# A change to a kernel

A Trainium2 kernel in raw Bass. Each change is traced through the code before it is run; then its result is given, and at the end why.

## The inputs

From the reference program:

~~~python
kernel_name = 'mk_xattn_ffn_d1_seqx_r8_4ef74f'
~~~

The reference program's inputs, by name, type and shape:

~~~text
x: float32 [32, 128, 128]
ctx_1024: float32 [32, 128, 128]
mask_BxS2_bf1: bool [32, 128]
L0_xattn_Wq: float32 [128, 128]
L0_xattn_Wkv: float32 [256, 128]
L0_xattn_Wc: float32 [128, 128]
L0_ffn_router_w: float32 [8, 128]
L0_ffn_w1: float32 [8, 512, 128]
L0_ffn_b1: float32 [8, 512]
L0_ffn_w2: float32 [8, 128, 512]
L0_ffn_b2: float32 [8, 128]
~~~

## The kernel

This version passes the check below. Parts that the changes do not touch are left out, as marked.

~~~python
import math
from contextlib import ExitStack
import concourse.bass as bass
from concourse import mybir
F32 = mybir.dt.float32
BF16 = mybir.dt.bfloat16
U8 = mybir.dt.uint8
I32 = mybir.dt.int32
U32 = mybir.dt.uint32
ALU = mybir.AluOpType
ACT = mybir.ActivationFunctionType
AX = mybir.AxisListType
P = 128
BATCH, SEQ, D = 32, 128, 128
HEADS = 16
HD = D // HEADS
PAIRS = HEADS // 2
GB = 4
GROUPS = BATCH // GB
GT = GB * SEQ
EPS = 1e-5
EXPERTS, FF = 8, 512
FC = FF // P
HALF = P // 2
SLOT = 2 * HD
SIDE_ROW = 6 * SLOT
SHIFT_ROW = SIDE_ROW + 3
ROWS = SIDE_ROW + 6
Q_PARTS = (0, 0, 1, 1, 0, 2)
K_PARTS = (0, 1, 0, 1, 2, 0)
SLOTS = 8
SIDE = 6
PART_DMAS = len(Q_PARTS)
UNITS = HEADS // 4
LAG = 3
LAST_SLOT = BATCH + LAG + 1
ROUND = BATCH // GB
RR = 3
ROUTE_AT = 2 * GB + 1
SENDS = {1: 1, 2: 2, 3: 3, 4: 2}
SENDS_LAST = {0: 3, 1: 3, 2: 2}
RING = 3
TOKENS = BATCH * SEQ
TOPK = 2
REGION = TOKENS + P
ROW = D + 2
TILES = TOKENS * TOPK // P + EXPERTS - 1
FIRST_ROUNDS = 6
FIRST_BATCHES = FIRST_ROUNDS * GB
FIRST = FIRST_BATCHES * SEQ * TOPK // P - EXPERTS
REST = TILES - FIRST
OLD_TILES = FIRST + EXPERTS + 7
FIRST_GROUPS = FIRST_BATCHES // GB
FOUND_AT = OLD_TILES + 3
TRING = 12
WRING = 6
AHEAD = 2
BULK = 8
PADS_AT = 24
LAST_SENDS_AT = 8
DROPPED = 2 * TOKENS + 1
VW = 16
WIDE = D + EXPERTS
XT_AT = GB + 1
PROJ = P
GAP_STEP = 13
PICKED_STEP = 12
RANKS_STEP = 14
ROUTE_STEPS = 20
PAD_CONSTS = 5
FIRST_STEPS = 20
PADS_STEP = FIRST_STEPS + 2
TABLE_STEPS = FIRST_STEPS + 30
def bf16_parts(value):
    import numpy as np
    rest, parts = np.float32(value), []
    for _ in range(3):
        bits = np.array(rest, np.float32).view(np.uint32)
        top = np.array((int(bits) & 0xFFFF0000), np.uint32).view(np.float32)
        parts.append(float(top))
        rest = np.float32(rest - top)
    return parts
def xattn_ffn(nc, x, ctx_t, mask, mask_t, wq_t, wkv_t, wc_t, router_t, w1_t, b1, w2_t, b2, out):
    stack = ExitStack()
    with stack:
        def sb(name, shape, dt=F32):
            return stack.enter_context(nc.sbuf_tensor(name, shape, dt))
        def ps(name, shape, dt=F32):
            return stack.enter_context(nc.psum_tensor(name, shape, dt))
        def sem(name):
            return stack.enter_context(nc.semaphore(name))
        xw = sb("xw", [P, BATCH, WIDE])
        xs = xw[:, :, 0:D]
        logits = xw[:, :, D:WIDE]
        x_t = sb("x_t", [P, GT])
        mask_rows8 = sb("mask_rows8", [GROUPS, GT], U8)
        mask_rows = sb("mask_rows", [GROUPS, GT], BF16)
        mask_cols8 = sb("mask_cols8", [P, BATCH], U8)
        mask_cols = sb("mask_cols", [P, BATCH])
        wq_sb = sb("wq_sb", [P, D])
        wq_c = sb("wq_c", [P, D])
        centre = sb("centre", [P, P])
        wkv_sb = sb("wkv_sb", [P, 2 * D])
        wc_wide = sb("wc_wide", [P, WIDE])
        ident_wide = sb("ident_wide", [P, WIDE])
        wc_sb, ident = wc_wide[:, 0:D], ident_wide[:, 0:P]
        ident_b = sb("ident_b", [P, P], BF16)
        ctx_sb = [sb(f"ctx{i}", [P, GT]) for i in range(RING)]
        kmask = [sb(f"kmask{i}", [P, GT], BF16) for i in range(RING)]
        kmask8 = [sb(f"kmask8_{i}", [P, GT], U8) for i in range(2)]
        ctx_m = [sb(f"ctx_m{i}", [P, GT]) for i in range(2)]
        stats, stats2 = (sb(name, [P, BATCH, 6]) for name in ("stats", "stats2"))
        rstd, var_eps, qscale, mean_diff, moment_sum, diff_sq = (
            sb(name, [P, BATCH]) for name in ("rstd", "var_eps", "qscale", "mean_diff", "moment_sum", "diff_sq"))
        moments2 = sb("moments2", [P, BATCH, 2])
        rstd2, var_eps2, offset = (sb(name, [P, BATCH]) for name in ("rstd2", "var_eps2", "offset"))
        minus_half = sb("minus_half", [P, 1])
        euler = sb("euler", [P, 1])
        zero = sb("zero", [P, 1])
        xq = sb("xq", [P, GB, D])
        xq_t = sb("xq_t", [P, GT])
        qpart = [sb(f"qpart{i}", [P, GT], BF16) for i in range(3)]
        kpart = [sb(f"kpart{i}", [P, GT], BF16) for i in range(3)]
        krest, qrest = sb("krest", [P, GT]), sb("qrest", [P, GT])
        SW = PAIRS * GT // 2
        stacks = sb("stacks", [P, 2 * RING * SW])
        kstack = [stacks[:, (2 * i) * SW:(2 * i + 1) * SW].bitcast(BF16).rearrange("p (i t) -> p i t", i=PAIRS)
                  for i in range(RING)]
        qstack = [stacks[:, (2 * i + 1) * SW:(2 * i + 2) * SW].bitcast(BF16).rearrange("p (i t) -> p i t", i=PAIRS)
                  for i in range(RING)]
        shift = [sb(f"shift{i}", [P, 2 * 4 * PAIRS]) for i in range(2)]
        shift4 = [t[:].rearrange("p (h r i) -> p h r i", h=2, r=4) for t in shift]
        shift_high = [t[:].bitcast(BF16).rearrange("p (c two) -> p c two", two=2)[:, :, 1] for t in shift]
        high4 = [t.rearrange("p (h r i) -> p h r i", h=2, r=4) for t in shift_high]
        shift_t = [sb(f"shift_t{i}", [2 * 4 * PAIRS, SEQ], BF16) for i in range(2)]
        probs = [sb(f"probs{i}", [P, HEADS * SEQ]) for i in range(2)]
        key_terms, query_terms = (t[0:GROUPS, :].bitcast(BF16)[:, 0:SLOTS * GT].rearrange("g (s t) -> g s t", s=SLOTS)
                                  for t in probs)
        values = [sb(f"values{i}", [P, GB, HEADS, 2 * VW]) for i in range(2)]
        values_at = [t[:].rearrange("p b (i h) c -> p (b i) (h c)", h=2).rearrange("p x (f w) -> p x f w", w=VW)[:, :, 0:4:3, :]
                     for t in values]
        denom = sb("denom", [P, HEADS])
        attn_t = sb("attn_t", [P, 2, SEQ])
        y = sb("y", [P, HEADS, HD])
        y_t = sb("y_t", [P, SEQ])
        router_sb = sb("router_sb", [P, EXPERTS])
        w1_ring = [sb(f"w1_ring{i}", [P, FF]) for i in range(WRING)]
        w2_sb = sb("w2_sb", [P, EXPERTS, FC, D])
        b1_cols = sb("b1_cols", [P, EXPERTS * FC])
        b2_sb = sb("b2_sb", [P, EXPERTS * D])
        wait_taker = sb("wait_taker", [P, 1])
        iota_i = sb("iota_i", [P, EXPERTS], I32)
        place_i = sb("place_i", [P, TOPK, BATCH], I32)
        first_row_i = sb("first_row_i", [P, EXPERTS], I32)
        tile_lim_i = sb("tile_lim_i", [1, 2 * TOKENS // P], I32)
        tile_no_i = sb("tile_no_i", [1, FIRST], I32)
        before = sb("before", [P, P], BF16)
        ones_b = sb("ones_b", [P, P], BF16)
        rows_out = [sb(f"rows_out{i}", [P, GB, TOPK, ROW]) for i in range(RR)]
        masked, tmp8 = ([sb(f"{name}{i}", [P, GB, EXPERTS]) for i in range(RR)] for name in ("masked", "tmp8"))
        chosen = [sb(f"chosen{i}", [P, TOPK, GB, EXPERTS]) for i in range(RR)]
        top = [[sb(f"top{k}_{i}", [P, GB]) for i in range(RR)] for k in range(TOPK)]
        index, gap, scaled_gap, ratio = ([sb(f"{name}{i}", [P, GB]) for i in range(RR)] for name in ("index", "gap", "scaled_gap", "ratio"))
        row_f = [sb(f"row_f{i}", [P, TOPK, GB]) for i in range(RR)]
        row_i = [sb(f"row_i{i}", [P, TOPK, GB], U32) for i in range(RR)]
        picked = sb("picked", [P, BATCH, EXPERTS], BF16)
        round_sum = sb("round_sum", [P, EXPERTS])
        carry = sb("carry", [P, ROUND + 1, EXPERTS], BF16)
        iota8, first_row, last_row = (sb(name, [P, EXPERTS]) for name in ("iota8", "first_row", "last_row"))
        last_row_i = sb("last_row_i", [1, EXPERTS], I32)
        pad_row = sb("pad_row", [P, ROW])
        y_out = [sb(f"y_out{i}", [P, D]) for i in range(TRING)]
        def carve(region):
            at = [0]
            def take(words):
                at[0] += words
                assert at[0] <= region.shape[1], (at[0], region.shape)
                return region[:, at[0] - words:at[0]]
            return take
        take = carve(stacks[:])
        found = [take(BATCH * D).rearrange("p (b d) -> p b d", b=BATCH) for _ in range(TOPK)]
        assert 2 * BATCH * D == 4 * SW
        xg = [take(ROW) for _ in range(TRING)]
        lone = carve(take(2 * TOKENS // P + FIRST + 2 * TILES + 8 * EXPERTS + 2 * EXPERTS * (TOKENS // P) + 12 * EXPERTS + 1
                          + 2 * max(FIRST * EXPERTS, REST * 2 * EXPERTS) + 2 * FIRST)[0:1])
        tile_lim, tile_no = lone(2 * TOKENS // P), lone(FIRST)
        expert_of, start_of = (lone(TILES).bitcast(I32) for _ in range(2))
        count, done, earlier, ceil_new = (lone(EXPERTS) for _ in range(4))
        floor_ceil = lone(2 * EXPERTS).rearrange("p (e k) -> p e k", k=2)
        ends = [lone(2 * EXPERTS) for _ in range(2)]
        steps_at = lone(2 * EXPERTS)
        tiles_of = lone(2 * EXPERTS)
        first_at = lone(2 * EXPERTS + 1)
        over = lone(2 * EXPERTS * (TOKENS // P)).rearrange("p (e k j) -> p e k j", e=EXPERTS, k=2)
        passed, passed2 = (lone(max(FIRST * EXPERTS, REST * 2 * EXPERTS)) for _ in range(2))
        expert_f, start_f = lone(FIRST), lone(FIRST)
        flat = [probs[i][:] for i in range(2)]
        xg_t = [flat[i][:, 0:P] for i in range(2)]
        biased = [flat[i][:, P:P + FF] for i in range(2)]
        hidden = [flat[i][:, P + FF:P + 2 * FF] for i in range(2)]
        y_sum = [flat[i][:, P + 2 * FF:2 * P + 2 * FF] for i in range(2)]
        smax = [ps(f"smax{i}", [P, 4, SEQ]) for i in range(2)]
        sexp = [ps(f"sexp{i}", [P, 4, SEQ]) for i in range(2)]
        prep = ps("prep", [P, GT])
        tail = ps("tail", [P, GT])
        heads = ps("heads", [P, GT])
        feed = ps("feed", [P, GT])
        shift_ps = prep[:].bitcast(BF16)[0:2 * 4 * PAIRS, 6 * SEQ:7 * SEQ]
        heads_ps = heads[:, 0:2 * SEQ].rearrange("p (h c) -> p h c", c=VW)
        first_total_ps, total_ps = feed[:, GT - EXPERTS:GT], tail[:, GT - EXPERTS:GT]
        rank_ps = [(tail if r == ROUND - 1 else feed)[:, 0:GB * EXPERTS] for r in range(ROUND)]
        proj_ps = prep[:, PROJ:PROJ + WIDE]
        up_ps = [smax[i][:].rearrange("p i q -> p (i q)") for i in range(2)]
        down_ps = [sexp[i][:].rearrange("p i q -> p (i q)")[:, 0:D] for i in range(2)]
        xg_ps = [prep[:, 0:P], heads[:, 0:P]]
        key_terms_d = nc.dram_tensor("key_terms_d", [GROUPS, 2, SLOTS, GT], BF16, kind="Internal").ap()
        query_terms_d = nc.dram_tensor("query_terms_d", [GROUPS, 2, SLOTS, GT], BF16, kind="Internal").ap()
        mask_d = nc.dram_tensor("mask_d", [GROUPS, GT], BF16, kind="Internal").ap()
        dispatch_d = nc.dram_tensor("dispatch_d", [EXPERTS * REGION + P, ROW], F32, kind="Internal").ap()
        result_d = nc.dram_tensor("result_d", [TOPK * TOKENS, D], F32, kind="Internal").ap()
        masks_loaded = sem("masks_loaded")
        x_loaded = [sem(f"x_loaded{i}") for i in range(4)]
        kv_loaded = sem("kv_loaded")
        q_weights_loaded = sem("q_weights_loaded")
        out_weights_loaded = sem("out_weights_loaded")
        router_loaded = sem("router_loaded")
        xt_turned = sem("xt_turned")
        xt_copied = sem("xt_copied")
        router_centred = sem("router_centred")
        router_set = sem("router_set")
        router_through = sem("router_through")
        wide_set = sem("wide_set")
        mask_prep = sem("mask_prep")
        mask_stored = sem("mask_stored")
        kmask_cast = sem("kmask_cast")
        terms_stored = sem("terms_stored")
        ctx_loaded = [sem(f"ctx_loaded{i}") for i in range(RING)]
        terms_loaded = sem("terms_loaded")
        k_loaded = sem("k_loaded")
        q_loaded = sem("q_loaded")
        shift_loaded = [sem(f"shift_loaded{i}") for i in range(2)]
        ident_zero = sem("ident_zero")
        ident_made = sem("ident_made")
        pow_set = sem("pow_set")
        iotas_made = sem("iotas_made")
        before_set = sem("before_set")
        ranks_set = sem("ranks_set")
        cleared = sem("cleared")
        shift_cleared = sem("shift_cleared")
        terms_cleared = sem("terms_cleared")
        centre_set = sem("centre_set")
        wq_centred = sem("wq_centred")
        wq_copied = sem("wq_copied")
        values_zero = sem("values_zero")
        values_set = sem("values_set")
        ln_stats = sem("ln_stats")
        ln_moments = sem("ln_moments")
        ln_var = sem("ln_var")
        ln_rstd = sem("ln_rstd")
        ln_scale = sem("ln_scale")
        ctx_masked = sem("ctx_masked")
        xq_ready = sem("xq_ready")
        xqt_done = sem("xqt_done")
        xqt_copied = sem("xqt_copied")
# ... lines 265 to 285 left out
        resid_done = sem("resid_done")
        ln2_stats = sem("ln2_stats")
        ln2_moments = sem("ln2_moments")
# ... lines 289 to 326 left out
        LN_PARTS = ((0, GB), (GB, 2 * GB), (2 * GB, 4 * GB), (4 * GB, BATCH))
        MASK_STEPS = 8
        def ctx_ready(eng, g):
            eng.wait_ge(ctx_loaded[g % RING], 32 * (g // RING + 1))
        def stack_ready(eng, g):
            eng.wait_ge(terms_loaded, 32 * (g + 1))
            eng.wait_ge(k_loaded, 16 * PART_DMAS * (g + 1))
            eng.wait_ge(q_loaded, 16 * PART_DMAS * (g + 1))
        def routed(eng, r, n):
            eng.wait_ge(route_steps[r % RR], ROUTE_STEPS * (r // RR) + n)
        def batches(r):
            return slice(GB * r, GB * (r + 1))
        def rows_gone(eng, r):
            eng.wait_ge(rows_sent[r % RR], 16 * TOPK * GB * (r // RR + 1))
        def feeding(s, lag):
            g, off = divmod(s + lag, GB)
            return g if off == 0 and 2 <= g < GROUPS else None
        def turning(s):
            g, off = divmod(s - XT_AT, GB)
            return g if off == 0 and 0 <= g < GROUPS else None
        def routing(s, lag):
            r, off = divmod(s - ROUTE_AT - lag, GB)
            return r if off == 0 and 0 <= r < ROUND - 1 else None
        def bulk_at(t):
            return t % BULK == 0 if t < FIRST else (t - FIRST) % BULK == 0
        def in_bulk(t):
            return (t if t < FIRST else t - FIRST) % BULK
        def ring_count(t, r):
            return 16 * ((t - r) // TRING + 1)
        def table_values(engine, row, t, high):
            return nc.values_load_multi_w_load_instructions(row[0:1, t:min(t + BULK, FIRST if t < FIRST else TILES)], engines=(engine,),
                                                            min_val=0, max_val=high,
                                                            skip_runtime_bounds_check_because="counts of at most TOKENS rows bound it")[1]
# ... lines 360 to 366 left out
            def load_ctx(g):
                sp.dma_start(ctx_sb[g % RING][:], ctx_t[:, g * GT:(g + 1) * GT]).then_inc(ctx_loaded[g % RING], 16)
                to, of = (kmask8[g], mask) if g < 2 else (kmask[g % RING], mask_d)
                sp.dma_start(to[:], of[g:g + 1, :].to_broadcast([P, GT])).then_inc(ctx_loaded[g % RING], 16)
# ... lines 371 to 388 left out
            def load_shift(n):
                sp.wait_ge(shift_copied, n + 1)
                rows = qstack[n // GB % RING][SIDE::2 * SLOTS]
                sp.dma_start(rows[:, :, n % GB * SEQ:(n % GB + 1) * SEQ], shift_t[n % 2][:]).then_inc(shift_loaded[n % 2], 16)
# ... lines 393 to 450 left out
            def load_tile(t, r, at):
                if t >= TRING:
                    sp.wait_ge(y_sent[r], ring_count(t - TRING, r))
                sp.dma_start(xg[r], dispatch_d[bass.ds(at, P), :]).then_inc(xg_loaded[r], 16)
            def load_w1(t, r, e):
                if t >= WRING:
                    sp.wait_ge(up_done, t - WRING + 1)
                sp.dma_start(w1_ring[r][:], w1_t.rearrange("p e f -> p (e f)")[:, bass.ds(e * FF, FF)]).then_inc(w1_loaded[r], 16)
            def store_pad(at):
                sp.dma_start(dispatch_d[bass.ds(at, P), :], pad_row[:]).then_inc(pads_sent, 16)
# ... lines 461 to 488 left out
            def store_out(g):
                part = slice(GB * g, GB * (g + 1))
                sp.wait_ge(found_added, 2 * (g + 1))
                sp.dma_start(out[:, part, :], xs[:, part, :]).then_inc(out_stored, 16)
# ... lines 493 to 504 left out
        def _(pool):
# ... lines 506 to 516 left out
            def clear_stack(i):
                nc.gpsimd.memset(stacks[:, 2 * i * SW:2 * (i + 1) * SW].bitcast(U32), 0).then_inc(cleared, 1)
            def mask_ctx(g):
                ctx_ready(pool, g)
                pool.wait_ge(kmask_cast, min(g, 1) + 1)
                if g >= 2:
                    pool.wait_ge(k_done, g - 1)
                nc.gpsimd.tensor_tensor(ctx_m[g % 2][:], ctx_sb[g % RING][:], kmask[g % RING][:], ALU.mult).then_inc(ctx_masked, 1)
# ... lines 525 to 540 left out
            def split_low(g, rest, parts, split):
                pool.wait_ge(split, 4 * g + 3)
                nc.gpsimd.tensor_tensor(parts[2][:], rest[:], parts[1][:], ALU.subtract).then_inc(split, 1)
# ... lines 544 to 590 left out
            def place_rows(r):
                if r >= RR:
                    rows_gone(pool, r - RR)
                for k in range(TOPK):
                    nc.gpsimd.tensor_copy(rows_out[r % RR][:, :, k, D + 1].bitcast(I32), place_i[:, k, batches(r)]).then_inc(rows_placed, 1)
            def copy_rows(r):
                pool.wait_ge(rows_normed, GB * (r + 1))
                rows = rows_out[r % RR]
                nc.gpsimd.tensor_copy(rows[:, :, 1, 0:D], rows[:, :, 0, 0:D]).then_inc(rows_copied, 1)
            def scale_gap(r):
                routed(pool, r, GAP_STEP)
                pool.wait_ge(ln2_rstd, r + 1)
                nc.gpsimd.tensor_tensor(scaled_gap[r % RR][:], gap[r % RR][:], rstd2[:, batches(r)], ALU.mult).then_inc(gap_scaled, 1)
            def share_ratio(r):
                pool.wait_ge(gap_scaled, r + 1)
                nc.gpsimd.tensor_tensor(ratio[r % RR][:], euler[:].to_broadcast([P, GB]), scaled_gap[r % RR][:], ALU.pow).then_inc(ratio_done, 1)
            def send_ready(r):
                routed(pool, r, ROUTE_STEPS)
                pool.wait_ge(rows_placed, TOPK * (r + 1))
                pool.wait_ge(rows_normed, GB * (r + 1))
                pool.wait_ge(rows_copied, r + 1)
            def send_row(r, n):
                k, b = divmod(n, GB)
                nc.gpsimd.indirect_dma_start(
                    out=dispatch_d, out_offset=bass.IndirectOffsetOnAxis(ap=row_i[r % RR][:, k, b:b + 1], axis=0),
                    in_=rows_out[r % RR][:, b, k, :], in_offset=None).then_inc(rows_sent[r % RR], 16)
            def pace(s, u):
                if s < BATCH:
                    pool.wait_ge(max_taken, UNITS * s + u)
                elif s - LAG < BATCH:
                    pool.wait_ge(exp_done, UNITS * (s - LAG) + u)
            sent = [0] * ROUND
            def send_next(r):
                if sent[r] == 0:
                    send_ready(r)
                send_row(r, sent[r])
                sent[r] += 1
            for s in range(LAST_SLOT + 1):
                if 0 < s <= BATCH:
                    split_shift(s - 1)
# ... lines 631 to 660 left out
                for lag, count in SENDS.items():
                    r = routing(s, 3 + lag)
                    if r is not None and r < FIRST_ROUNDS - 1:
                        for _ in range(count):
# ... lines 665 to 667 left out
                            send_next(r)
                if s - LAST_SLOT + len(SENDS_LAST) > 0:
                    for _ in range(SENDS_LAST[s - LAST_SLOT + len(SENDS_LAST) - 1]):
                        send_next(FIRST_ROUNDS - 1)
                r = routing(s, 3)
# ... lines 673 to 680 left out
            def between(t):
                n, off = divmod(t - LAST_SENDS_AT, 3)
                if off == 0 and 0 <= n < TOPK * GB:
                    send_next(ROUND - 1)
# ... lines 685 to 698 left out
        def _(act):
# ... lines 700 to 703 left out
            def split_k(g, bank):
                act.wait_ge(k_done, g + 1)
                if g:
                    act.wait_ge(k_loaded, 16 * PART_DMAS * g)
                nc.scalar.activation(kpart[0][:], bank[:], ACT.Copy).then_inc(k_split, 1)
            def split_k_rest(g):
                act.wait_ge(k_split, 4 * g + 2)
                nc.scalar.activation(kpart[1][:], krest[:], ACT.Copy).then_inc(k_split, 1)
            def copy_xqt(g, bank):
                act.wait_ge(xqt_done, g + 1)
                if g:
                    act.wait_ge(q_done, g)
                nc.scalar.activation(xq_t[:], bank[:], ACT.Copy).then_inc(xqt_copied, 1)
            def split_q(g, bank):
                act.wait_ge(q_done, g + 1)
                if g:
                    act.wait_ge(q_loaded, 16 * PART_DMAS * g)
                nc.scalar.activation(qpart[0][:], bank[:], ACT.Copy).then_inc(q_split, 1)
            def split_q_rest(g):
                act.wait_ge(q_split, 4 * g + 2)
                nc.scalar.activation(qpart[1][:], qrest[:], ACT.Copy).then_inc(q_split, 1)
# ... lines 725 to 738 left out
            def copy_xt(g):
                act.wait_ge(xt_turned, g + 1)
                if g:
                    act.wait_ge(proj_done, GB * g)
                nc.scalar.activation(x_t[:], heads[:], ACT.Copy).then_inc(xt_copied, 1)
            def copy_attn(n):
                act.wait_ge(attn_done, n + 1)
                if n:
                    act.wait_ge(heads_done, n)
                nc.scalar.activation(attn_t[:].rearrange("p c q -> p (c q)"), tail[:, 0:2 * SEQ], ACT.Copy).then_inc(attn_copied, 1)
# ... lines 749 to 755 left out
            def copy_yt(n):
                act.wait_ge(yt_done, n + 1)
                if n:
                    act.wait_ge(proj_done, n)
                nc.scalar.activation(y_t[:], prep[:, 0:SEQ], ACT.Copy).then_inc(yt_copied, 1)
            def residual(n):
                act.wait_ge(proj_done, n + 1)
                nc.scalar.activation(xw[:, n, :], proj_ps, ACT.Copy).then_inc(resid_done, 1)
# ... lines 764 to 771 left out
            def share_ratio(r):
                act.wait_ge(gap_scaled, r + 1)
                nc.scalar.activation(ratio[r % RR][:], scaled_gap[r % RR][:], ACT.Exp).then_inc(ratio_done, 1)
            def copy_rows(r):
                act.wait_ge(rows_normed, GB * (r + 1))
                rows = rows_out[r % RR]
                nc.scalar.activation(rows[:, :, 1, 0:D], rows[:, :, 0, 0:D], ACT.Copy).then_inc(rows_copied, 1)
# ... lines 779 to 789 left out
            split_q_rest(1)
            for s in range(LAST_SLOT + 1):
                e, a, p = s - LAG, s - LAG - 1, s - LAG - 2
                if 0 <= e < BATCH:
                    exp(e, 0)
# ... lines 795 to 847 left out
            def copy_xg(t, i):
                act.wait_ge(xg_turned, t + 1)
                nc.scalar.activation(xg_t[i], xg_ps[i], ACT.Copy).then_inc(xg_copied, 1)
            def gelu(t, i):
                act.wait_ge(bias_added, t + 1)
                nc.scalar.activation(hidden[i], biased[i], ACT.Gelu).then_inc(gelu_done, 1)
            def gate_y(t, i, r):
                act.wait_ge(y_summed, t + 1)
                nc.scalar.activation(y_out[r][:], y_sum[i], ACT.Copy, scale=xg[r][:, D:D + 1]).then_inc(y_gated, 1)
# ... lines 857 to 876 left out
        def _(pe):
            def project_k(g, bank):
                pe.wait_ge(ctx_masked, g + 1)
                nc.tensor.matmul(bank[:], wkv_sb[:, 0:D], ctx_m[g % 2][:], start=True, stop=True).then_inc(k_done, 1)
            def turn_xq(g, bank):
                pe.wait_ge(xq_ready, g + 1)
                for b in range(GB):
                    last = nc.tensor.transpose(bank[:, b * SEQ:(b + 1) * SEQ], xq[:, b, :], ident[:])
                last.then_inc(xqt_done, 1)
            def project_q(g, bank):
                pe.wait_ge(xqt_copied, g + 1)
                nc.tensor.matmul(bank[:], wq_c[:], xq_t[:], start=True, stop=True).then_inc(q_done, 1)
# ... lines 889 to 940 left out
            def turn_x(g, n):
                pe.wait_ge(y_ready, n)
                for b in range(GB):
                    last = nc.tensor.transpose(heads[:, b * SEQ:(b + 1) * SEQ], xs[:, GB * g + b, :], ident)
                last.then_inc(xt_turned, 1)
# ... lines 946 to 952 left out
            def turn_y(n):
                pe.wait_ge(y_ready, n + 1)
                if n:
                    pe.wait_ge(resid_done, n)
                nc.tensor.transpose(prep[:, 0:SEQ], y[:].rearrange("p h d -> p (h d)"), ident[:]).then_inc(yt_done, 1)
            def project_y(n):
                pe.wait_ge(yt_copied, n + 1)
                pe.wait_ge(shift_copied, min(n + LAG + 2, BATCH))
                pe.wait_ge(xt_copied, n // GB + 1)
                nc.tensor.matmul(proj_ps, x_t[:, n % GB * SEQ:(n % GB + 1) * SEQ], ident_wide[:], start=True, stop=False)
                nc.tensor.matmul(proj_ps, y_t[:], wc_wide[:], start=False, stop=True).then_inc(proj_done, 1)
# ... lines 964 to 980 left out
            def route_outputs():
                pe.wait_ge(router_set, 2)
                nc.tensor.matmul(heads[:, 0:EXPERTS], y_t[:], ident_wide[:, D:WIDE], start=True, stop=True).then_inc(router_through, 1)
# ... lines 984 to 993 left out
            project_q(1, heads)
            for s in range(LAST_SLOT + 1):
                m, e = s if s < BATCH else None, s - LAG if 0 <= s - LAG < BATCH else None
                a, p = s - LAG - 1, s - LAG - 2
                if m is not None and m % GB == 0:
                    stack_ready(pe, m // GB)
# ... lines 1000 to 1062 left out
            def turn_tile(t, i, r, first=False):
                pe.wait_ge(xg_loaded[r], ring_count(t, r))
                if not first:
                    pe.wait_ge(xg_copied, t)
                nc.tensor.transpose(xg_ps[i], xg[r][:, 0:D], ident[:]).then_inc(xg_turned, 1)
# ... lines 1068 to 1110 left out
        def _(dve):
# ... lines 1112 to 1116 left out
            def row_stats(first, end):
                for n in range(first, end):
                    nc.vector.bn_stats(stats[:, n, :], xs[:, n, :]).then_inc(ln_stats, 1)
            def row_moments(part):
                at = slice(*LN_PARTS[part])
                dve.wait_ge(ln_stats, at.stop)
                nc.vector.tensor_tensor(mean_diff[:, at], stats[:, at, 1], stats[:, at, 4], ALU.subtract).then_inc(ln_moments, 1)
                nc.vector.tensor_tensor(moment_sum[:, at], stats[:, at, 2], stats[:, at, 5], ALU.add).then_inc(ln_moments, 1)
                dve.wait_ge(ln_moments, 4 * part + 2)
                nc.vector.scalar_tensor_tensor(out=diff_sq[:, at], in0=mean_diff[:, at], scalar=0.25, in1=mean_diff[:, at],
                                               op0=ALU.mult, op1=ALU.mult).then_inc(ln_moments, 1)
                nc.vector.tensor_scalar(moment_sum[:, at], moment_sum[:, at], 1.0 / D, EPS,
                                        ALU.mult, ALU.add).then_inc(ln_moments, 1)
                dve.wait_ge(ln_moments, 4 * part + 4)
                nc.vector.tensor_tensor(var_eps[:, at], moment_sum[:, at], diff_sq[:, at], ALU.add).then_inc(ln_var, 1)
            def split_rest(g, bank, rest, parts, split):
                dve.wait_ge(split, 4 * g + 1)
                nc.vector.tensor_tensor(rest[:], bank[:], parts[0][:], ALU.subtract).then_inc(split, 1)
# ... lines 1135 to 1143 left out
            def normalise(n):
# ... lines 1145 to 1149 left out
                nc.vector.tensor_tensor(y[:], heads_ps[:, :, 0:HD],
                                        denom[:].rearrange("p (h o) -> p h o", o=1).to_broadcast([P, HEADS, HD]),
                                        ALU.mult).then_inc(y_ready, 1)
            def row_stats2(n):
                dve.wait_ge(resid_done, n + 1)
                nc.vector.bn_stats(stats2[:, n, :], xs[:, n, :]).then_inc(ln2_stats, 1)
            def row_moments2(n):
                dve.wait_ge(ln2_stats, n + 1)
                nc.vector.bn_aggr(moments2[:, n, :], stats2[:, n, :]).then_inc(ln2_moments, 1)
            def row_var2(r):
                at = batches(r)
                dve.wait_ge(ln2_moments, at.stop)
                nc.vector.tensor_scalar(moments2[:, at, 0], moments2[:, at, 0], -1.0, None, ALU.mult).then_inc(ln2_minus, 1)
                nc.vector.tensor_scalar(var_eps2[:, at], moments2[:, at, 1], EPS, None, ALU.add).then_inc(ln2_var, 1)
            def ids():
                return iota8[:].rearrange("p (o e) -> p o e", o=1).to_broadcast([P, GB, EXPERTS])
            def wide(t, r):
                return t[r % RR][:].rearrange("p (b o) -> p b o", o=1).to_broadcast([P, GB, EXPERTS])
            def top_of(r, k):
                i, src = r % RR, (logits[:, batches(r), :], masked[r % RR][:])[k]
                if k:
                    routed(dve, r, 6)
                else:
                    dve.wait_ge(resid_done, GB * (r + 1))
                nc.vector.tensor_reduce(top[k][i][:], src, AX.X, ALU.max).then_inc(route_steps[i], 1)
            def mark_equal(r, k):
                i, src = r % RR, (logits[:, batches(r), :], masked[r % RR][:])[k]
                routed(dve, r, (1, 7)[k])
                nc.vector.tensor_tensor(tmp8[i][:], src, wide(top[k], r), ALU.is_equal).then_inc(route_steps[i], 1)
            def mark_number(r, k):
                i = r % RR
                routed(dve, r, (2, 8)[k])
                nc.vector.scalar_tensor_tensor(out=tmp8[i][:], in0=tmp8[i][:], scalar=-float(EXPERTS), in1=ids(),
                                               op0=ALU.mult, op1=ALU.add).then_inc(route_steps[i], 1)
            def first_number(r, k):
                i = r % RR
                routed(dve, r, (3, 9)[k])
                nc.vector.tensor_reduce(index[i][:], tmp8[i][:], AX.X, ALU.min).then_inc(route_steps[i], 1)
            def choose(r, k):
                i = r % RR
                routed(dve, r, (4, 10)[k])
                nc.vector.scalar_tensor_tensor(out=chosen[i][:, k], in0=ids(), scalar=-float(EXPERTS), in1=wide(index, r),
                                               op0=ALU.add, op1=ALU.is_equal).then_inc(route_steps[i], 1)
            def mask_first(r):
                i = r % RR
                routed(dve, r, 5)
                nc.vector.scalar_tensor_tensor(out=masked[i][:], in0=chosen[i][:, 0], scalar=-3.0e38, in1=logits[:, batches(r), :],
                                               op0=ALU.mult, op1=ALU.add).then_inc(route_steps[i], 1)
            def pick(r):
                routed(dve, r, PICKED_STEP - 1)
                nc.vector.tensor_tensor(picked[:, batches(r), :], chosen[r % RR][:, 0], chosen[r % RR][:, 1],
                                        ALU.add).then_inc(route_steps[r % RR], 1)
            def top_gap(r):
                routed(dve, r, 7)
                nc.vector.tensor_tensor(gap[r % RR][:], top[1][r % RR][:], top[0][r % RR][:], ALU.subtract).then_inc(route_steps[r % RR], 1)
            def sum_round(r):
                routed(dve, r, PICKED_STEP)
                nc.vector.tensor_reduce(round_sum[:], picked[:, batches(r), :].rearrange("p b e -> p e b"), AX.X,
                                        ALU.add).then_inc(summed, 1)
            def carry_on(r):
                dve.wait_ge(summed, r + 1)
                if r:
                    dve.wait_ge(carried, r)
                nc.vector.tensor_tensor(carry[:, r + 1, :], carry[:, r, :], round_sum[:], ALU.add).then_inc(carried, 1)
# ... lines 1214 to 1225 left out
            def row_numbers(r):
                i = r % RR
                routed(dve, r, RANKS_STEP + 1)
                nc.vector.tensor_reduce(row_f[i][:].rearrange("p k b -> p (k b)"), chosen[i][:].rearrange("p k b e -> p (k b) e"), AX.X,
                                        ALU.add).then_inc(route_steps[i], 1)
            def row_indices(r):
                i = r % RR
                routed(dve, r, RANKS_STEP + 2)
                nc.vector.tensor_copy(row_i[i][:], row_f[i][:]).then_inc(route_steps[i], 1)
            def share_sum(r):
                i = r % RR
                dve.wait_ge(ratio_done, r + 1)
                nc.vector.tensor_scalar(index[i][:], ratio[i][:], 1.0, None, ALU.add).then_inc(route_steps[i], 1)
            def share_first(r):
                i = r % RR
                if r >= RR:
                    rows_gone(dve, r - RR)
                routed(dve, r, ROUTE_STEPS - 2)
                nc.vector.reciprocal(rows_out[i][:, :, 0, D], index[i][:]).then_inc(route_steps[i], 1)
            def share_second(r):
                i = r % RR
                routed(dve, r, ROUTE_STEPS - 1)
                nc.vector.tensor_tensor(rows_out[i][:, :, 1, D], rows_out[i][:, :, 0, D], ratio[i][:], ALU.mult).then_inc(route_steps[i], 1)
            steps = [0]
            def step(ins):
                steps[0] += 1
                ins.then_inc(mask_prep, 1)
            def cast_kmask(g):
                ctx_ready(dve, g)
                nc.vector.tensor_copy(kmask[g][:], kmask8[g][:]).then_inc(kmask_cast, 1)
            dve.wait_ge(x_loaded[0], 16)
            row_stats(0, GB)
            row_moments(0)
            cast_kmask(0)
            dve.wait_ge(masks_loaded, 32)
            step(nc.vector.tensor_copy(mask_rows[:], mask_rows8[:]))
            step(nc.vector.tensor_scalar(mask_cols[:], mask_cols8[:], float(HD) ** -0.5, None, ALU.mult))
            dve.wait_ge(mask_prep, 1)
            dve.wait_ge(terms_cleared, 3)
            for s in range(3):
                step(nc.vector.tensor_scalar(key_terms[:, 2 * s + 1, :], mask_rows[:], -neg[s], neg[s], ALU.mult, ALU.add))
                step(nc.vector.tensor_copy(query_terms[:, 2 * s + 1, :], mask_rows[:]))
            assert steps[0] == MASK_STEPS
            cast_kmask(1)
            split_rest(0, feed, krest, kpart, k_split)
            dve.wait_ge(x_loaded[1], 16)
            row_stats(GB, 2 * GB)
            row_moments(1)
            split_rest(0, prep, qrest, qpart, q_split)
            split_rest(1, tail, krest, kpart, k_split)
            consts = [0]
            def const(ins):
                consts[0] += 1
                ins.then_inc(consts_made, 1)
                dve.wait_ge(consts_made, consts[0])
            table = [0]
            def link(ins):
                table[0] += 1
                ins.then_inc(table_steps, 1)
                dve.wait_ge(table_steps, table[0])
            def spread(t, n):
                return t.rearrange("p (e o) -> p e o", o=1).to_broadcast([1, t.shape[1], n])
            def by_tile(t, n):
                return t.rearrange("p (o e) -> p o e", o=1).to_broadcast([1, n, t.shape[1]])
            def first(t):
                return t[:, 0:FIRST * EXPERTS].rearrange("p (t e) -> p t e", e=EXPERTS)
            def rest(t):
                return t[:, 0:REST * 2 * EXPERTS].rearrange("p (t e) -> p t e", e=2 * EXPERTS)
            def hop(n, by, width):
                a, b = ends[n % 2], ends[(n + 1) % 2]
                link(nc.vector.tensor_copy(b[:, 0:by], a[:, 0:by]))
                link(nc.vector.tensor_tensor(b[:, by:width], a[:, by:width], a[:, 0:width - by], ALU.add))
            def table_first(part):
                whole = floor_ceil[:, :, 1]
                if part == 0:
                    dve.wait_ge(total_done, 1)
                    link(nc.vector.tensor_copy(count, first_total_ps[0:1, :]))
                    link(nc.vector.tensor_tensor(over.rearrange("p e k j -> p e (k j)"), spread(count, 2 * TOKENS // P),
                                                 by_tile(tile_lim, EXPERTS), ALU.is_gt))
                    link(nc.vector.tensor_reduce(floor_ceil, over, AX.X, ALU.add))
                    link(nc.vector.tensor_copy(ends[0][:, 0:EXPERTS], whole))
                    hop(0, 1, EXPERTS)
                if part == 1:
                    hop(1, 2, EXPERTS)
                    hop(2, 4, EXPERTS)
                    link(nc.vector.tensor_tensor(earlier, ends[1][:, 0:EXPERTS], whole, ALU.subtract))
                    link(nc.vector.tensor_scalar(earlier, earlier, -1.0, float(FIRST), ALU.mult, ALU.add))
                    link(nc.vector.scalar_tensor_tensor(out=done, in0=earlier, scalar=0.0, in1=whole, op0=ALU.max, op1=ALU.min))
                if part == 2:
                    link(nc.vector.tensor_scalar(steps_at[:, 0:EXPERTS], whole, -float(P), float(REGION), ALU.mult, ALU.add))
                    link(nc.vector.tensor_tensor(first(passed), spread(tile_no, EXPERTS), by_tile(ends[1][:, 0:EXPERTS], FIRST), ALU.is_ge))
                    link(nc.vector.tensor_reduce(expert_f, first(passed), AX.X, ALU.add))
                    link(nc.vector.tensor_copy(expert_of[:, 0:FIRST], expert_f))
                    link(nc.vector.tensor_tensor(first(passed2), first(passed), by_tile(steps_at[:, 0:EXPERTS], FIRST), ALU.mult))
                    link(nc.vector.tensor_reduce(start_f, first(passed2), AX.X, ALU.add))
                    link(nc.vector.scalar_tensor_tensor(out=start_of[:, 0:FIRST], in0=tile_no, scalar=float(P), in1=start_f,
                                                        op0=ALU.mult, op1=ALU.add))
                    assert table[0] == FIRST_STEPS, table[0]
            for s in range(LAST_SLOT + 1):
                m, a, p = s, s - LAG - 1, s - LAG - 2
                if m < BATCH:
                    take_max(m, 0)
                if s == 0:
                    split_rest(1, heads, qrest, qpart, q_split)
                if s == 5:
                    dve.wait_ge(iotas_made, 5)
                    const(nc.vector.tensor_copy(first_row[:], first_row_i[:]))
                    const(nc.vector.tensor_copy(iota8[:], iota_i[:]))
                    const(nc.vector.memset(carry[:, 0, :], 0.0))
                    const(nc.vector.memset(pad_row[:], 0.0))
                    const(nc.vector.memset(pad_row[:, D + 1:D + 2].bitcast(I32), DROPPED))
                    assert consts[0] == PAD_CONSTS
                r = routing(s, 4)
                late = r is not None and r < FIRST_ROUNDS - 1
                if late:
                    row_indices(r)
                r = routing(s, 2)
                if r is not None:
                    mark_number(r, 1)
                r = routing(s, 1)
                if r is not None:
                    choose(r, 0)
                g = feeding(s, 4)
                if g is not None:
                    split_rest(g, feed, qrest, qpart, q_split)
                if 0 <= p - 1 < BATCH:
                    row_stats2(p - 1)
                r = routing(s, 0)
                if r is not None:
                    top_of(r, 0)
                r = routing(s, 2)
                if r is not None:
                    first_number(r, 1)
                if m < BATCH:
                    take_max(m, 1)
                if late:
                    share_sum(routing(s, 4))
                r = routing(s, 0)
                if r is not None:
                    mark_equal(r, 0)
                r = routing(s, 1)
                if r is not None:
                    mask_first(r)
                r = routing(s, 2)
                if r is not None:
                    choose(r, 1)
                g = feeding(s, 6)
                if g is not None:
                    split_rest(g, feed, krest, kpart, k_split)
                if 0 <= p - 1 < BATCH:
                    row_moments2(p - 1)
                r = routing(s, 1)
                if r is not None:
                    top_of(r, 1)
                if m < BATCH:
                    take_max(m, 2)
                if late:
                    share_first(routing(s, 4))
                r = routing(s, 0)
                if r is not None:
                    mark_number(r, 0)
                    row_var2(r)
                r = routing(s, 1)
                if r is not None:
                    mark_equal(r, 1)
                r = routing(s, 2)
                if r is not None:
                    pick(r)
                    top_gap(r)
                r = routing(s, 3)
                if r is not None:
                    row_ranks(r)
                if m < BATCH:
                    take_max(m, 3)
                if late:
                    share_second(routing(s, 4))
                r = routing(s, 0)
                if r is not None:
                    first_number(r, 0)
                r = routing(s, 2)
                if r is not None:
                    sum_round(r)
                r = routing(s, 3)
                if r is not None:
                    row_terms(r)
                if 0 <= a < BATCH:
                    normalise(a)
                r = routing(s, 2)
                if r is not None:
                    carry_on(r)
                r = routing(s, 3)
                if r is not None:
                    row_numbers(r)
                if r is not None and r >= FIRST_ROUNDS - 1:
                    row_indices(r)
                    share_sum(r)
                    share_first(r)
                    share_second(r)
                if s == LAST_SLOT - 4:
                    dve.wait_ge(sexp_done, UNITS * FIRST_BATCHES)
                    const(nc.vector.tensor_copy(tile_lim, tile_lim_i[:]))
                    const(nc.vector.tensor_copy(tile_no, tile_no_i[:]))
                if LAST_SLOT - 3 <= s < LAST_SLOT:
                    table_first(s - LAST_SLOT + 3)
                if s == 0:
                    dve.wait_ge(x_loaded[2], 16)
                    row_stats(2 * GB, 4 * GB)
                    row_moments(2)
                if s in (1, 2, 3, 4):
                    if s == 1:
                        dve.wait_ge(x_loaded[3], 16)
                    row_stats(GB * (s + 3), GB * (s + 4))
                    if s == 4:
                        row_moments(3)
            def route_last(r):
                row_stats2(BATCH - 1)
                top_of(r, 0)
                row_moments2(BATCH - 1)
                mark_equal(r, 0)
                row_var2(r)
                mark_number(r, 0)
                first_number(r, 0)
                choose(r, 0)
                mask_first(r)
                top_of(r, 1)
                mark_equal(r, 1)
                mark_number(r, 1)
                first_number(r, 1)
                choose(r, 1)
                pick(r)
                top_gap(r)
                sum_round(r)
                carry_on(r)
            def between(t):
                r = ROUND - 1
                if t == 1:
                    norm_rows(r)
                if t == 2:
                    row_ranks(r)
                    row_terms(r)
                if t == 3:
                    row_numbers(r)
                    row_indices(r)
                if t == 4:
                    share_sum(r)
                    share_first(r)
                    share_second(r)
                if 6 <= t < 16:
                    table_second(t - 6)
            def norm_rows(r):
                dve.wait_ge(offset_made, r + 1)
                rows_gone(dve, r - RR)
                for b in range(GB):
                    n = GB * r + b
                    nc.vector.tensor_scalar(rows_out[r % RR][:, b, 0, 0:D], xs[:, n, :], rstd2[:, n:n + 1], offset[:, n:n + 1],
                                            ALU.mult, ALU.add).then_inc(rows_normed, 1)
            def table_second(part):
                if part == 0:
                    dve.wait_ge(total_done, 2)
                    link(nc.vector.tensor_tensor(last_row[:], total_ps, first_row[:], ALU.add))
                    link(nc.vector.tensor_copy(last_row_i[:], last_row[0:1, :]))
                    assert table[0] == PADS_STEP
                    link(nc.vector.tensor_tensor(count, last_row[0:1, :], first_row[0:1, :], ALU.subtract))
                if part == 1:
                    link(nc.vector.tensor_tensor(over[:, :, 0, :], spread(count, TOKENS // P),
                                                 tile_lim[:, 0:TOKENS // P].rearrange("p (o j) -> p o j", o=1).to_broadcast([1, EXPERTS, TOKENS // P]),
                                                 ALU.is_gt))
                    link(nc.vector.tensor_reduce(ceil_new, over[:, :, 0, :], AX.X, ALU.add))
                    link(nc.vector.tensor_tensor(tiles_of[:, 0:EXPERTS], floor_ceil[:, :, 0], done, ALU.subtract))
                if part == 2:
                    link(nc.vector.tensor_tensor(tiles_of[:, EXPERTS:], ceil_new, floor_ceil[:, :, 0], ALU.subtract))
                    link(nc.vector.scalar_tensor_tensor(out=first_at[:, 0:EXPERTS], in0=done, scalar=float(P), in1=first_row[0:1, :],
                                                        op0=ALU.mult, op1=ALU.add))
                    link(nc.vector.scalar_tensor_tensor(out=first_at[:, EXPERTS:2 * EXPERTS], in0=floor_ceil[:, :, 0], scalar=float(P),
                                                        in1=first_row[0:1, :], op0=ALU.mult, op1=ALU.add))
                if part == 3:
                    link(nc.vector.memset(first_at[:, 2 * EXPERTS:], float(EXPERTS * REGION)))
                    link(nc.vector.tensor_copy(ends[0], tiles_of))
                    hop(0, 1, 2 * EXPERTS)
                if part == 4:
                    hop(1, 2, 2 * EXPERTS)
                    hop(2, 4, 2 * EXPERTS)
                if part == 5:
                    hop(3, 8, 2 * EXPERTS)
                    link(nc.vector.tensor_tensor(steps_at, first_at[:, 1:], first_at[:, 0:2 * EXPERTS], ALU.subtract))
                if part == 6:
                    link(nc.vector.scalar_tensor_tensor(out=steps_at, in0=tiles_of, scalar=-float(P), in1=steps_at,
                                                        op0=ALU.mult, op1=ALU.add))
                    link(nc.vector.tensor_tensor(rest(passed), spread(tile_no[:, 0:REST], 2 * EXPERTS), by_tile(ends[0], REST), ALU.is_ge))
                if part == 7:
                    link(nc.vector.tensor_reduce(expert_f[:, 0:REST], rest(passed), AX.X, ALU.add))
                    link(nc.vector.tensor_tensor(rest(passed2), rest(passed), by_tile(steps_at, REST), ALU.mult))
                    link(nc.vector.tensor_reduce(start_f[:, 0:REST], rest(passed2), AX.X, ALU.add))
                if part == 8:
                    link(nc.vector.scalar_tensor_tensor(out=start_f[:, 0:REST], in0=tile_no[:, 0:REST], scalar=float(P), in1=start_f[:, 0:REST],
                                                        op0=ALU.mult, op1=ALU.add))
                    link(nc.vector.tensor_scalar(start_of[:, FIRST:], start_f[:, 0:REST], first_at[:, 0:1], float(EXPERTS * REGION),
                                                 ALU.add, ALU.min))
                    link(nc.vector.tensor_scalar(start_f[:, 0:REST], expert_f[:, 0:REST], float(EXPERTS), float(EXPERTS), ALU.is_ge, ALU.mult))
                if part == 9:
                    link(nc.vector.tensor_tensor(expert_f[:, 0:REST], expert_f[:, 0:REST], start_f[:, 0:REST], ALU.subtract))
                    link(nc.vector.tensor_scalar(expert_of[:, FIRST:], expert_f[:, 0:REST], float(EXPERTS - 1), None, ALU.min))
                    assert table[0] == TABLE_STEPS, table[0]
            def add_found(g):
                part = slice(GB * g, GB * (g + 1))
                dve.wait_ge(found_loaded[g], 32)
                for k in range(TOPK):
                    nc.vector.tensor_tensor(xs[:, part, :], xs[:, part, :], found[k][:, part, :], ALU.add).then_inc(found_added, 1)
                    if not k:
                        dve.wait_ge(found_added, 2 * g + 1)
            def add_bias(t, i, e):
                dve.wait_ge(up_done, t + 1)
                if t >= 2:
                    dve.wait_ge(gelu_done, t - 1)
                bias = b1_cols[:, bass.ds(e * FC, FC)].rearrange("p (c o) -> p c o", o=1).to_broadcast([P, FC, P])
                nc.vector.tensor_tensor(biased[i].rearrange("p (c t) -> p c t", c=FC),
                                        up_ps[i].rearrange("p (c t) -> p c t", c=FC), bias, ALU.add).then_inc(bias_added, 1)
            def sum_y(t, i, e):
                dve.wait_ge(down_done, t + 1)
                if t >= 2:
                    dve.wait_ge(y_gated, t - 1)
                nc.vector.tensor_tensor(y_sum[i], down_ps[i], b2_sb[:, bass.ds(e * D, D)], ALU.add).then_inc(y_summed, 1)
            route_last(ROUND - 1)
            dve.wait_ge(bias_loaded, 32)
            experts = table_values(mybir.EngineType.DVE, expert_of, 0, EXPERTS - 1)
            for t in range(TILES):
                before_e = experts[in_bulk(t - 1)] if t else None
                if t and bulk_at(t):
                    experts = table_values(mybir.EngineType.DVE, expert_of, t, EXPERTS - 1)
                add_bias(t, t % 2, experts[in_bulk(t)])
                if t:
                    sum_y(t - 1, (t - 1) % 2, before_e)
                between(t)
                g, off = divmod(t - FOUND_AT - 2 * TOPK, TOPK)
                if off == 0 and 0 <= g < FIRST_GROUPS - 1:
                    add_found(g)
            sum_y(TILES - 1, (TILES - 1) % 2, experts[in_bulk(TILES - 1)])
            for g in range(FIRST_GROUPS - 1, GROUPS):
                add_found(g)
def kernel(x, ctx_1024, mask_BxS2_bf1, L0_xattn_Wq, L0_xattn_Wkv, L0_xattn_Wc, L0_ffn_router_w, L0_ffn_w1, L0_ffn_b1,
           L0_ffn_w2, L0_ffn_b2):
    import numpy as np
    import concourse.bacc as bacc
    from concourse import mybir as mb
    from concourse.bass_utils import run_bass_kernel_spmd
    def lay(a):
        return np.ascontiguousarray(a)
    def pair_columns(w_t):
        return w_t.reshape(D, PAIRS, 2, HD).transpose(0, 2, 3, 1).reshape(D, D)
    x, ctx = np.asarray(x), np.asarray(ctx_1024)
    mask = np.asarray(mask_BxS2_bf1).view(np.uint8)
    wkv_t = np.asarray(L0_xattn_Wkv).T
    arrays = {
        "x": lay(x.transpose(1, 0, 2)),
        "ctx_t": lay(ctx.transpose(2, 0, 1).reshape(D, BATCH * SEQ)),
        "mask": lay(mask.reshape(GROUPS, GT)),
        "mask_t": lay(mask.T),
        "wq_t": lay(pair_columns(np.asarray(L0_xattn_Wq).T)),
        "wkv_t": lay(np.concatenate([pair_columns(wkv_t[:, :D]), wkv_t[:, D:]], axis=1)),
        "wc_t": lay(np.asarray(L0_xattn_Wc).T),
        "router_t": lay(np.asarray(L0_ffn_router_w).T),
        "w1_t": lay(np.asarray(L0_ffn_w1).transpose(2, 0, 1)),
        "b1": lay(np.asarray(L0_ffn_b1).reshape(1, EXPERTS * FF)),
        "w2_t": lay(np.asarray(L0_ffn_w2).reshape(EXPERTS, D, FC, P).transpose(3, 0, 2, 1)),
        "b2": lay(np.asarray(L0_ffn_b2).reshape(1, EXPERTS * D)),
    }
    nc = bacc.Bacc("TRN2", target_bir_lowering=False, num_devices=1)
    args = [nc.dram_tensor(f"{name}_dram", a.shape, mb.dt.from_np(a.dtype), kind="ExternalInput").ap()
            for name, a in arrays.items()]
    out = nc.dram_tensor("out_dram", (SEQ, BATCH, D), mb.dt.float32, kind="ExternalOutput").ap()
    xattn_ffn(nc, *args, out)
    r = run_bass_kernel_spmd(nc, [{f"{name}_dram": a for name, a in arrays.items()}], core_ids=[0])
    return r.results[0]["out_dram"].transpose(1, 0, 2)
~~~

## The check

Each version is built for the chip and then run in the instruction-level simulator with its race detector on. The run must end, and the outputs must be finite and agree with the reference within bounds. A version can fail by a data race, a semaphore race, a deadlock, NaN or inf, wrong values, a read of memory that it has not written, or a refusal by the build. The simulator fills memory that was never written with NaN and refuses most reads of bytes that still belong to an earlier tile. The race detector takes semaphore waits and drains, with what follows from them, as order. Queue order serves between TensorE's matmuls and transposes, except in the row-tile case below; on another engine it does not order a compute instruction's write after an earlier compute instruction's read, whatever the distance. It also counts as data races, when nothing orders them, two engines on one PSUM bank and 32-partition quadrant, reads included; two matmuls from different row tiles of one tiling mode into one bank and quadrant; and two Pool instructions in which different Q7 cores both read or both write the same 16 partitions, the cores being counted from each operand's start partition. A wait on an engine's compute instruction covers its earlier compute instructions. Most reads of SBUF or PSUM bytes last written under another tensor's name are refused, padding included.

## Change 1, to the kernel above

~~~diff
--- before.py
+++ after.py
@@ -32,8 +32,8 @@
 SIDE = 6
 PART_DMAS = len(Q_PARTS)
 UNITS = HEADS // 4
-LAG = 3
-LAST_SLOT = BATCH + LAG + 1
+LAG = 2
+LAST_SLOT = BATCH + GB
 ROUND = BATCH // GB
 RR = 3
 ROUTE_AT = 2 * GB + 1
@@ -61,7 +61,7 @@
 DROPPED = 2 * TOKENS + 1
 VW = 16
 WIDE = D + EXPERTS
-XT_AT = GB + 1
+XT_AT = GB + LAG - 2
 PROJ = P
 GAP_STEP = 13
 PICKED_STEP = 12
~~~

### Trace

1. The diff, in order. Hunk 1: `LAG` goes from 3 to 2, and `LAST_SLOT` from `BATCH + LAG + 1` to `BATCH + GB`. This touches every `e`, `a` and `p` index, `pace`, and the `shift_copied` wait of `project_y`. Hunk 2: `XT_AT` becomes `GB + LAG - 2`, which moves the `turning` slots, the `heads` bank and `x_t`.

2. Numbers. `LAST_SLOT` was 32+3+1 = 36 and is now 32+4 = 36, so the loops still run s = 0..36. `XT_AT` was 5 and is now 4. On DVE, `a` was s-4 and is s-3; `p` was s-5 and is s-4. The last batch, `p` = 31, moves from s=36 to s=35.

3. Does the earlier `turning` clobber `x_t` or `heads`? Group g now turns at s = 4+4g, where `p` = 4g and `a` = 4g+1. Before, at s = 5+4g, `p` and `a` were the same numbers. `copy_xt` waits `proj_done` at 4g, whose last batch 4g-1 belongs to slot s-1. `project_y(4g)` waits `xt_copied` g+1. The last turn is g=7 at s=32. The relation to the attention stages is preserved; the argument `n` given to `turn_x` is on a left-out line.

4. Does `project_y` still wait for the shift sharing `prep`? `min(n + LAG + 2, BATCH)` was n+5 = s and is n+4 = s with the new `p`. At s=4, n=0, it asks 4; at s=20, n=16, it asks 20; at s=35, n=31, it asks 32. Shifts through s-1 give exactly s increments, so this neither starves nor weakens the wait. The transposes and copies of the shift are partly left out.

5. Can the shorter lag starve `exp`? At slot s, `e` = s-2, while `split_shift(s - 1)` belongs to the same slot, so the shift for s-2 was begun one slot earlier. `pace` at s=33 asks `exp_done` 4*31+u, at most 128 for u up to 4; at s=34, 32 is outside the range. No cycle appears in printed lines.

6. Routing: `routing(s, 0)` gives r=0 at s=9 and r=6 at s=33. `top_of(6, 0)` asks `resid_done` 28, batch 27, at `p` slot 31. `row_var2(6)` asks `ln2_moments` 28, and `row_moments2(27)` runs at s=32. Routing therefore only gains slack.

7. Is each batch still given its LN2 statistics once? The loop has `if 0 <= p - 1 < BATCH: row_stats2(p - 1)` and the same for `row_moments2`. With p-1 = s-5: s=5 gives 0, s=20 gives 15, s=36 gives 31. Formerly s=36 gave 30. After the loop, `route_last` still begins with `row_stats2(BATCH - 1)` and later calls `row_moments2(BATCH - 1)`. Batch 31 is processed twice.

8. First pass, s=36: `bn_stats` for batch 31 raises `ln2_stats` to 32; `bn_aggr` waits for 32 and raises `ln2_moments` to 32. Is the second `bn_stats` write unordered after that read? `routing(36, 3)` is r=6, and `row_numbers(6)` waits for `routed(..., RANKS_STEP + 1)`. If `row_terms(6)` supplies the last of those counts, which is on a left-out line, that wait covers the earlier `bn_aggr`. This overwrite may be ordered.

9. Second pass: `row_stats2(31)` writes `stats2[:, 31, :]` with increment 33. `top_of(7, 0)` follows; its only wait is `resid_done` 32. Then `row_moments2(31)` does `dve.wait_ge(ln2_stats, n + 1)`, which is 32 and was met in s=36. Its `bn_aggr` reads the bytes increment 33 guards, and nothing between waits for that increment. Does VectorE order make this safe? The Trainium skill's VectorE page says the per-op DRAIN does not make a same-engine read-after-write safe without a semaphore. The read is unordered with the write.

10. The same stale count recurs: `row_var2(7)` waits `ln2_moments` for 32, already met, while the second `bn_aggr` carries increment 33. Between them `mark_equal(7, 0)` waits for `top_of`, which precedes that `bn_aggr`, so it does not cover it. `moments2[:, 31, :]` is then read and its mean rewritten in place without order.

11. Weighing: repeated statistics would give equal numbers from unchanged `xs`, so values are not the first concern. The unordered write and read of `stats2[:, 31, :]` on DVE occurs on every schedule and rests wholly on printed lines; `moments2` comes next. The semaphores only rise past their waits, so no hang follows. The forecast is a data race at the start of `route_last`.

Verdict before the run: it fails with a data race (chance of passing: 4 in 100).

### Result

The version failed with a data race.

~~~text
RaceCondition: Single-core race (core 0)
READ(stats2) without proper synchronization with prior op WRITE(stats2) which is DVE instruction #535, but this READ is only synchronized with DVE instructions through #533.
Prior Instruction I-10904 : DVE BNStats wait:S[resid_done]>=32 out=[dt.float32@stats2_set+186:[[192, 128], [1, 6]]] in=[dt.float32@xw_set+4216:[[4352, 128], [1, 128]]]  update:S[ln2_stats]++1
Current Instruction I-10908 : DVE BNStatsAggregate wait:S[ln2_stats]>=32 out=[dt.float32@moments2_set+62:[[64, 128], [1, 2]]] in=[dt.float32@stats2_set+186:[[192, 128], [1, 6]]]  update:S[ln2_moments]++1
~~~

## Trying a fix

Step 9 already found this fault: #535 is the repeated `row_stats2(31)` in `route_last`, and I-10908's `ln2_stats`>=32 was met by the slot-36 write, leaving order only through #533. `LAG = 2` set it off. Dropping both `route_last` repeats also cures step 10's stale `ln2_moments` wait and keeps the earlier statistics.

~~~diff
--- before.py
+++ after.py
@@ -1439,7 +1439,5 @@
                         row_moments(3)
             def route_last(r):
-                row_stats2(BATCH - 1)
                 top_of(r, 0)
-                row_moments2(BATCH - 1)
                 mark_equal(r, 0)
                 row_var2(r)
~~~

Each batch now gets one `bn_stats` and one `bn_aggr`: `p - 1` runs through 31 at slot 36. Both semaphores end at 32, so `row_var2(7)` waits for the real last aggregate. `mark_equal(7, 0)` still waits for `top_of(7, 0)`, which follows the slot-36 work. No count goes short in printed lines. The remaining risk is a second fault in the tail, or in left-out lines that use `LAG` or `LAST_SLOT`. Chance of passing: 85 in 100.

The patched version passed the check.

The run confirms that batch 31 needs no second pass: statistics taken in slot 36 give accepted values without a race. The patch cures the fault, since the repeated write and stale waits are gone rather than fenced. It gives up only duplicate work and keeps all of the change. Stopping both loop guards before batch 31 is another place to mend. The patched version was not run on a chip.

## Why change 1 failed

A wait for a count orders a read only after the increments it needs to reach that count. Before the change, the `route_last` calls were the only ones for batch 31, so the last increment that the wait needed came from the very write being read.

The rule that queue order on that engine does not make a read after a write safe comes from the message and from the Trainium skill's VectorE page.

Chip (not run): the reported read would get equal numbers either way, since `xs` for batch 31 is unchanged between the passes and the first write was complete. `top_of` also stands between the pair, and the page measured that one intervening VectorE instruction removes staleness. Only the checker objects to this pair.

The trace in hindsight. Step 7 found the duplicate call, and step 9 gave the exact pair and the stale count.

Step 4 is false in "Shifts through s-1 give exactly s increments": at its own s=35 there are 32 shifts, not 35. The cap of 32 is still right.

Step 8 rested on the left-out `row_terms`. The printed code closes it: at s=36 `row_indices(6)` waits `RANKS_STEP + 2`, the increment of `row_numbers(6)`, which is issued after the first `bn_aggr`. The message likewise reports the later read and not that overwrite.

Step 10's second fault in `moments2` is real by the same count, though the failing run stopped earlier. The patched version lacks it, because the second `bn_aggr` is gone. The pass also settles the doubts left in steps 3 to 5 for the simulator.

To carry over. When a pipeline lag shrinks but the loop's last slot is kept, recount which item each guarded stage reaches in the last trip, and look for epilogue calls that handle that item again, since a wait for n + 1 is already met on the second pass.
